# A change to a kernel

A Trainium2 kernel in Tile for eight cores. Each change is traced through the code before it is run; then its result is given, and at the end why.

## The inputs

From the reference program:

~~~python
kernel_name = 'mk_metaformer_d1_conv_nchw128_r4_de9199'
_drawn_inputs = setup_float32
def setup_float32(seed: int=0):
    np.random.seed(seed)
    _w = jnp.asarray
    def _rec_inputs():
        import jax
        import jax.numpy as jnp
        _gk = jax.random.key(0)
        x = -7.109e-05 + 0.9999 * jax.random.normal(jax.random.fold_in(_gk, 1), (8, 32, 64, 64), jnp.float32)
        return x
    x = _rec_inputs()
    def _L0_conv_setup():
        import jax, jax.numpy as jnp
        import numpy as np
        HEADS = 4
        DIM_HEAD = 32
        LN_EPS = 1e-05
        key = jax.random.key(0)
        k1, k2, k3 = jax.random.split(key, 3)
        B, C, T, F = (8, 32, 64, 64)
        hidden = HEADS * DIM_HEAD
        x = jax.random.normal(k1, (B, C, T, F), dtype=jnp.float32)
        w_qkv = jax.random.normal(k2, (hidden * 3, C), dtype=jnp.float32) * (1.0 / np.sqrt(C))
        b_qkv = jnp.zeros((hidden * 3,), dtype=jnp.float32)
        w_out = jax.random.normal(k3, (C, hidden), dtype=jnp.float32) * (1.0 / np.sqrt(hidden))
        b_out = jnp.zeros((C,), dtype=jnp.float32)
        g_ln = jnp.ones((C,), dtype=jnp.float32)
        return {'x': x, 'w_qkv': w_qkv, 'b_qkv': b_qkv, 'w_out': w_out, 'b_out': b_out, 'g_ln': g_ln}
    _L0_conv_all = _L0_conv_setup()
    _L0_conv_in = {k: v for k, v in _L0_conv_all.items() if k in ('w_qkv', 'b_qkv', 'w_out', 'b_out', 'g_ln')}
    del _L0_conv_all
    def _L0_ffn_setup():
        import jax, jax.numpy as jnp
        import numpy as np
        B, N, D, C, E, K = (8, 2048, 32, 32, 8, 2)
        key = jax.random.key(0)
        k0, k1, k2 = jax.random.split(key, 3)
        x = jax.random.normal(k0, (B, N, D), dtype=jnp.float32)
        router_w = jax.random.normal(k1, (D, E), dtype=jnp.float32) * 0.05
        router_b = jnp.zeros((E,), dtype=jnp.float32)
        expert_w = jax.random.normal(k2, (E, D, C), dtype=jnp.float32) * (1.0 / np.sqrt(D))
        expert_b = jnp.zeros((E, C), dtype=jnp.float32)
        return {'x': x, 'router_w': router_w, 'router_b': router_b, 'expert_w': expert_w, 'expert_b': expert_b}
    _L0_ffn_all = _L0_ffn_setup()
    _L0_ffn_in = {k: v for k, v in _L0_ffn_all.items() if k in ('router_w', 'router_b', 'expert_w', 'expert_b')}
    del _L0_ffn_all
    return {'x': x, 'L0_conv_w_qkv': _L0_conv_in['w_qkv'], 'L0_conv_b_qkv': _L0_conv_in['b_qkv'], 'L0_conv_w_out': _L0_conv_in['w_out'], 'L0_conv_b_out': _L0_conv_in['b_out'], 'L0_conv_g_ln': _L0_conv_in['g_ln'], 'L0_ffn_router_w': _L0_ffn_in['router_w'], 'L0_ffn_router_b': _L0_ffn_in['router_b'], 'L0_ffn_expert_w': _L0_ffn_in['expert_w'], 'L0_ffn_expert_b': _L0_ffn_in['expert_b']}
def setup_float32(seed=0):
    import zlib
    import numpy as np
    out = dict(_drawn_inputs(seed))
    spreads = {'L0_conv_b_qkv': (0.0, 2.0),
     'L0_conv_b_out': (0.0, 0.1),
     'L0_conv_g_ln': (1.0, 0.2),
     'L0_ffn_router_b': (0.0, 0.1),
     'L0_ffn_expert_b': (0.0, 0.1)}
    factors = {'L0_conv_w_qkv': 8.0, 'L0_conv_w_out': 8.0}
    for name, (base, spread) in spreads.items():
        noise = np.random.default_rng([zlib.crc32(name.encode()), seed]).standard_normal(out[name].shape)
        drawn = base * np.exp(spread * noise) if base else spread * noise
        out[name] = jnp.asarray(drawn.astype(out[name].dtype))
    for name, factor in factors.items():
        out[name] = (out[name] * factor).astype(out[name].dtype)
    return out
def setup_inputs():
    return {k: jnp.asarray(v).astype(jnp.bfloat16) for k, v in setup_float32(0).items()}
~~~

## The kernel

This version passes the check below. Lines that stand in the diff are not repeated here, as marked.

~~~python
import numpy as np
import ml_dtypes
import concourse.bass as bass
from concourse import mybir
from concourse.libnrt import logical_to_physical_core_id, PhysicalAddress
from concourse.replica_groups import get_dma_mask_from_physical
F32 = mybir.dt.float32
F32R = mybir.dt.float32r
BF = mybir.dt.bfloat16
I32 = mybir.dt.int32
ACT = mybir.ActivationFunctionType
ALU = mybir.AluOpType
AX = mybir.AxisListType
ENG = mybir.EngineType
LN_EXP_SET = 6
NORM2_LIMIT = 160.0
def input_shard_spec():
    return {"x": (("core_a", "core_b", "hbm"), None, None, None)}
def kernel(tc, ins, outs):
    nc = tc.nc
    x_d = ins["x"]
    wqkv, bqkv = ins["L0_conv_w_qkv"], ins["L0_conv_b_qkv"]
    wout, bout, gln = ins["L0_conv_w_out"], ins["L0_conv_b_out"], ins["L0_conv_g_ln"]
    rw, rb = ins["L0_ffn_router_w"], ins["L0_ffn_router_b"]
    ew, eb = ins["L0_ffn_expert_w"], ins["L0_ffn_expert_b"]
    out = outs[0]
    p = np.arange(128)
    eye = np.eye(128)
    bdg = (p[:, None] // 32 == p[None, :] // 32).astype(np.float64)
    cen = eye - bdg / 32.0
    gm = (p[:, None] // 32 == np.arange(4)[None, :]).astype(np.float64)
    z = np.zeros((128, 44))
    for i in range(44):
        if i % 16 >= 12:
            z[:, i] = gm[:, i % 16 - 12]
    last = (p % 32 == 31).astype(np.float64)[:, None]
    sel = np.zeros((128, 4, 128))
    for t in range(4):
        for g in range(4):
# ... lines 40 to 52 stand in the diff
        nc.vector.memset(wz[:], 0.0)
        xv = x_d[:, :, :, :].rearrange("b c (g t) f -> (b g) c (t f)", g=4)
        x = P.tile([128, 1024], BF, name="x")
        cb = P.tile([128, NCB], BF, name="cb")
        nc.sync.dma_start(out=x[:, 0:512], in_=xv[:, :, 0:512])
        nc.scalar.dma_start(out=cb[:], in_=cb_d[:, :])
        wb3 = P.tile([128, 3, 33], BF, name="wb3")
        nc.sync.dma_start(out=x[:, 512:1024], in_=xv[:, :, 512:1024])
        nc.scalar.dma_start(out=wb3[:, :, 0:32], in_=wqkv[:, :].rearrange("(s p) c -> p s c", s=3))
        nc.sync.dma_start(out=wb3[:, :, 32:33], in_=bqkv[:].rearrange("(s p) -> p s", s=3).unsqueeze(2))
        won = P.tile([32, 128], BF, name="won")
        nc.sync.dma_start(out=won[:], in_=wout[:, :])
        sel = P.tile([128, 4, 128], BF, name="sel")
        nc.sync.dma_start(out=sel[:].rearrange("p a b -> p (a b)"), in_=se_d[:, :])
# ... lines 67 to 72 stand in the diff
        rwr = P.tile([128, 8], BF, name="rwr")
        nc.sync.dma_start(out=rwr[:], in_=rw[:, :].unsqueeze(0).to_broadcast([4, 32, 8]))
        rbt = P.tile([128, 8], BF, name="rbt")
        nc.sync.dma_start(out=rbt[:], in_=rb[:].unsqueeze(0).to_broadcast([128, 8]))
        ebr = P.tile([32, 32], BF, name="ebr")
        nc.sync.dma_start(out=ebr[:], in_=eb[:, :].unsqueeze(0).to_broadcast([4, 8, 32]))
        ewr = P.tile([128, 8, 32], BF, name="ewr")
        for g in range(4):
            nc.gpsimd.dma_start(out=ewr[32 * g:32 * g + 32, :, :], in_=ew[:, :, :].rearrange("e d c -> d e c"))
        eps1 = P.tile([128, 1], F32, name="eps1")
        nc.vector.memset(eps1[:], 1e-6)
        eps2 = P.tile([128, 1], F32, name="eps2")
        nc.vector.memset(eps2[:], 1e-5)
        onec = P.tile([128, 1], BF, name="onec")
        nc.vector.memset(onec[:], 1.0)
        xt = P.tile([128, 32, 32], BF, name="xt")
# ... lines 89 to 107 stand in the diff
        nc.tensor.matmul(vas[0], bdgb, sq[:, parts[0]], start=True, stop=True)
        nc.tensor.matmul(xcs[2][:], cenb, x[:, parts[2]], start=True, stop=True)
        nc.tensor.matmul(vas[1], bdgb, sq[:, parts[1]], start=True, stop=True)
        nc.vector.tensor_copy(wr[:], wb3[:, 0:2, 0:32].unsqueeze(2).to_broadcast([128, 2, 4, 32]))
        tp = PC.tile([128, 2, 128], BF, name="pt")
        for i in range(2):
            nc.tensor.transpose(tp[:, i, :], wr[:, i].rearrange("p g c -> p (g c)"), ident)
# ... lines 115 to 121 stand in the diff
            nc.scalar.activation(ln[:], vas[i], ACT.Ln, bias=eps1[:, 0:1])
            rs = W.tile([128, w], F32, name="rs%d" % w)
            nc.scalar.activation(rs[:], ln[:], ACT.Exp, scale=-0.5)
            if i == 0:
                nc.vector.tensor_copy(wT[:], tp[:])
            if i == 1:
                bqf = P.tile([128, 1], F32, name="bqf")
                nc.vector.tensor_copy(bqf[:], wb3[:, 0, 32:33])
            nc.vector.tensor_tensor(xl[:, s], xcs[i][:, 0:w], rs[:], ALU.mult)
        wqT, wkT = wT[:, 0, :], wT[:, 1, :]
        bocg = P.tile([128, 1], F32, name="bocg")
        boc = bocg[:, 0:1]
        glf = P.tile([128, 1], F32, name="glf")
        wvr = P.tile([128, 4, 32], BF, name="wvr")
        gx = P.tile([128, 4, 33], BF, name="gx")
        nc.gpsimd.tensor_copy(gx[:, :, 32:33], lastb.unsqueeze(1).to_broadcast([128, 4, 1]))
        nc.gpsimd.tensor_tensor(wvr[:, :, 0:31], wb3[:, 2, 0:31].unsqueeze(1).to_broadcast([128, 4, 31]),
# ... lines 139 to 162 stand in the diff
        wos = P.tile([128, 1], F32, name="wos")
        woc = P.tile([128, 32], F32, name="woc")
        wom = P.tile([128, 4, 32], BF, name="wom")
        rk = P.tile([128, 1], F32, name="rk")
        mo = P.tile([128, 32], BF, name="mo")
        def grp(g):
            return slice(32 * g, 32 * g + 32)
        def true_max():
            ones = P.tile([128, 128], BF, name="ones")
            nc.vector.memset(ones[:], 1.0)
            mk8 = P.tile([128, 8], F32, name="mk8")
            for g in range(4):
                for h in range(2):
                    kc = PB.tile([128, 512], F32, name="b")
                    nc.tensor.matmul(kc[:], wkT[grp(g), :], xl[grp(g), halves[h]], start=True, stop=True)
                    nc.vector.reduce_max(mk8[:, 2 * g + h:2 * g + h + 1], kc[:], AX.X)
            mk = P.tile([128, 1], BF, name="mk")
            nc.vector.reduce_max(mk[:], mk8[:], AX.X)
            mkp = PB.tile([1, 128], F32, name="b")
            nc.tensor.matmul(mkp[:], mk[:], ident, start=True, stop=True)
            nmk = P.tile([128, 128], BF, name="nmk")
            nc.vector.memset(nmk[:], 0.0)
            nc.vector.tensor_scalar(nmk[0:1, :], mkp[:], -1.0, None, ALU.mult)
            bqp = PB.tile([1, 128], BF, name="b")
            nc.tensor.transpose(bqp[:], wb3[:, 0, 32:33], ident)
            bqr = P.tile([128, 128], BF, name="bqr")
            nc.vector.memset(bqr[:], 0.0)
            nc.vector.tensor_copy(bqr[0:1, :], bqp[:])
            mq = P.tile([128, 8, 4, 4], BF, name="mq")
            nmq = P.tile([128, 1024], BF, name="nmq")
            nc.vector.memset(nmq[:], 0.0)
            for hh in range(2):
                for g in range(4):
                    qp = PB.tile([128, 4, 128], F32, name="b")
                    nc.tensor.matmul(qp[:], ones[:], bqr[:].unsqueeze(1).to_broadcast([128, 4, 128]), start=True, stop=False)
                    for t in range(4):
                        b = 128 * (4 * hh + t)
                        nc.tensor.matmul(qp[:, t, :], xl[grp(g), b:b + 128], wqT[grp(g), :], start=False, stop=t == 3)
                    nc.vector.reduce_max(mq[:, 4 * hh:4 * hh + 4, g, :], qp[:].rearrange("p t (h d) -> p t h d", d=32), AX.X)
            for h in range(2):
                mqp = PB.tile([16, 512], BF, name="b")
                for t in range(4):
                    nc.tensor.transpose(mqp[:, 128 * t:128 * t + 128],
                                        mq[:, 4 * h + t].rearrange("p g h -> p (g h)"), ident)
                nc.vector.tensor_scalar(nmq[0:16, halves[h]], mqp[:], -1.0, None, ALU.mult)
            return ones, nmk, nmq
        def q_exp(h, g2, nmq):
            s = halves[h]
            qc = PA.tile([128, 2, 512], F32, name="a")
            if nmq is not None:
                for i in range(2):
                    nc.tensor.matmul(qc[:, i, :], sel[:, 2 * g2 + i, :], nmq[:, s], start=True, stop=False)
            for i in range(2):
                g = 2 * g2 + i
# ... lines 217 to 223 stand in the diff
                                     qe[:, g, 512 * h + 128 * t:512 * h + 128 * t + 128], start=t == 0, stop=t == 3)
            return sp
        def q_ln(sp):
            lq = W.tile([128, 128], F32, name="lq")
            nc.scalar.activation(lq[:], sp[:], ACT.Ln)
            return lq
        def q_recip(lq):
            rq = W.tile([128, 128], BF, name="rq")
            nc.scalar.activation(rq[:], lq[:], ACT.Exp, scale=-1.0)
            return rq
        def q_spread(g2, rq):
            rp = PA.tile([128, 2, 512], F32, name="a")
            for t in range(4):
                for i in range(2):
                    g = 2 * g2 + i
                    nc.tensor.matmul(rp[:, i, 128 * t:128 * t + 128], sel[grp(g), t, :], rq[grp(g), :], start=True, stop=True)
            return rp
        def q_spread1(g2, rq):
            rp = [PB.tile([128, 512], F32, name="b") for _ in range(2)]
            for t in range(4):
                for i in range(2):
                    g = 2 * g2 + i
                    nc.tensor.matmul(rp[i][:, 128 * t:128 * t + 128], sel[grp(g), t, :], rq[grp(g), :], start=True, stop=True)
            return rp
        def q_norm1(h, g, rp):
            nc.vector.tensor_tensor(qn[:, g, halves[h]], rp[:], qe[:, g, halves[h]], ALU.mult)
        def q_norm(h, g2, rp):
            g = slice(2 * g2, 2 * g2 + 2)
            nc.vector.tensor_tensor(qn[:, g, halves[h]], rp[:], qe[:, g, halves[h]], ALU.mult)
        def k_exp(hh, g2, shift):
            kp = PA.tile([128, 2, 4, 128], F32, name="a")
            if shift is not None:
                ones, nmk = shift
                for i in range(2):
                    nc.tensor.matmul(kp[:, i], ones[:], nmk[:].unsqueeze(1).to_broadcast([128, 4, 128]), start=True, stop=False)
            for t in range(4):
                b = 128 * (4 * hh + t)
                for i in range(2):
                    g = 2 * g2 + i
                    nc.tensor.matmul(kp[:, i, t, :], xl[grp(g), b:b + 128], wkT[grp(g), :],
                                     start=shift is None, stop=shift is None or t == 3)
            ke = W.tile([128, 2, 4, 128], BF, name="ke")
            nc.scalar.activation(ke[:], kp[:], ACT.Exp)
            return ke
        def k_sums(pt, hh, g2, ke):
            for t in range(4):
                for i in range(2):
                    j = (2 * t + i) % 4
                    first = hh == 0 and g2 == 0 and t < 2
                    end = hh == 1 and g2 == 1 and t >= 2
                    nc.tensor.matmul(pt[grp(j), :], xt[:, 16 * hh + 4 * t + 2 * g2 + i, :], ke[:, i, t, :], start=first, stop=end)
        wsq = P.tile([128, 2, 33], BF, name="wsq")
        wsf = P.tile([128, 2, 33], F32, name="wsf")
        wn2 = P.tile([128, 2], F32, name="wn2")
        bad = P.tile([128, 2], BF, name="bad")
        flag = P.tile([1, 1], I32, name="flag")
        def bound():
            nc.vector.tensor_tensor(wsq[:], wb3[:, 0:2, :], coef, ALU.mult)
            nc.vector.tensor_tensor(wsf[:], wsq[:], wb3[:, 0:2, :], ALU.mult)
            nc.vector.reduce_sum(wn2[:], wsf[:], AX.X)
            nc.vector.tensor_scalar(bad[:], wn2[:], NORM2_LIMIT, None, ALU.is_ge)
            bdp = PB.tile([1, 1], F32, name="b")
            nc.tensor.matmul(bdp[:], onec[:], bad[:, 0:1], start=True, stop=False)
            nc.tensor.matmul(bdp[:], onec[:], bad[:, 1:2], start=False, stop=True)
            nc.vector.tensor_scalar(flag[:], bdp[:], 0.0, None, ALU.is_gt)
        def attention(shifts, first):
            shift, nmq = shifts
            q_exp(0, 0, nmq)
            q_exp(0, 1, nmq)
            if first:
                xtp = PC.tile([128, 32, 32], BF, name="pt")
                for t in range(4):
                    nc.tensor.transpose(xtp[:, 4 * t:4 * t + 4, :].rearrange("p g c -> p (g c)"),
                                        xl[:, 128 * t:128 * t + 128], ident)
                nc.vector.tensor_copy(xt[:, 0:16, 0:31], xtp[:, 0:16, 0:31])
            ke00 = k_exp(0, 0, shift)
            if first:
                for t in range(4, 8):
                    nc.tensor.transpose(xtp[:, 4 * t:4 * t + 4, :].rearrange("p g c -> p (g c)"),
                                        xl[:, 128 * t:128 * t + 128], ident)
                nc.vector.tensor_copy(xt[:, 16:32, 0:31], xtp[:, 16:32, 0:31])
                wtp = PB.tile([128, 32], BF, name="b")
                nc.tensor.transpose(wtp[:], won[:], ident[0:32, 0:32])
            ke01 = k_exp(0, 1, shift)
            sp = q_sums(0)
            lq = q_ln(sp)
            rq = q_recip(lq)
            if first:
                nc.vector.reduce_sum(wos[:], wtp[:], AX.X)
                nc.vector.tensor_scalar(wos[:], wos[:], -1.0 / 32.0, None, ALU.mult)
                nc.vector.tensor_scalar(woc[:], wtp[:], wos[:, 0:1], 32.0 ** -0.5 / 4096.0, ALU.add, ALU.mult)
                nc.vector.tensor_tensor(wom[:], woc[:].unsqueeze(1).to_broadcast([128, 4, 32]),
                                        gmb.unsqueeze(2).to_broadcast([128, 4, 32]), ALU.mult)
            pt = PC.tile([128, 128], F32, name="pt")
            k_sums(pt, 0, 0, ke00)
            if first:
                bound()
            ke10 = k_exp(1, 0, shift)
            ra, rb = q_spread1(0, rq)
            if first:
# ... lines 324 to 329 stand in the diff
            ke11 = k_exp(1, 1, shift)
            ra, rb = q_spread1(1, rq)
            if first:
                bp = PB.tile([128, 1], F32, name="b")
                nc.tensor.matmul(bp[:], cenb, bog[:, 0:1], start=True, stop=True)
            k_sums(pt, 1, 0, ke10)
            q_norm1(0, 2, ra)
            q_exp(1, 0, nmq)
            k_sums(pt, 1, 1, ke11)
            nc.vector.tensor_copy(pts[:], pt[:])
            q_norm1(0, 3, rb)
            if first:
                nc.vector.tensor_copy(bocg[:, 0:1], bp[:])
            mp = PB.tile([128, 33], F32, name="b")
            for h in range(4):
                nc.tensor.matmul(mp[grp(h), :], pts[:, grp(h)], gx[:, h, :], start=True, stop=True)
            q_exp(1, 1, nmq)
            nc.vector.reciprocal(rk[:], mp[:, 32:33])
            nc.vector.tensor_scalar(mo[:], mp[:, 0:32], rk[:, 0:1], None, ALU.mult)
        attention((None, None), True)
        need = nc.values_load(flag[0:1, 0:1], engines=(ENG.PE, ENG.Activation, ENG.DVE), min_val=0, max_val=1)
        with tc.If(need, preferred_fallthrough_block=False):
# ... lines 352 to 365 stand in the diff
                    nc.tensor.matmul(self.op[grp(g), :], mo[:], qn[:, g, self.s], start=True, stop=True)
            def square2(self):
                self.sq2 = W.tile([128, 512], BF, name="sq2")
                nc.scalar.activation(self.sq2[:], self.op[:], ACT.Square, bias=boc)
            def var2(self):
                self.va = PB.tile([128, 512], F32, name="b")
                nc.tensor.matmul(self.va[:], bdgb, self.sq2[:], start=True, stop=True)
            def ln2(self):
                self.ln = W.tile([128, 512], F32, name="ln512")
                nc.scalar.activation(self.ln[:], self.va[:], ACT.Ln, bias=eps2[:, 0:1])
            def exp2(self):
                self.rs = W.tile([128, 512], F32, name="rs512")
                nc.scalar.activation(self.rs[:], self.ln[:], ACT.Exp, scale=-0.5)
            def norm2(self):
                nc.vector.scalar_tensor_tensor(tmp[:, self.s], self.op[:], boc, self.rs[:], ALU.add, ALU.mult)
            def center(self):
                self.tc = PB.tile([128, 512], F32, name="b")
                nc.tensor.matmul(self.tc[:], cenb, x[:, self.s], start=True, stop=False)
                nc.tensor.matmul(self.tc[:], cgr[:], tmp[:, self.s], start=False, stop=True)
# ... lines 385 to 400 stand in the diff
                self.r3 = W.tile([128, 4, 4], F32, name="r3")
                nc.scalar.activation(self.r3[:], l3[:], ACT.Exp, scale=-0.5)
            def experts(self, u):
                y = [PA.tile([128, 2, 2, 256], F32, name="a") for _ in range(2)]
# ... lines 405 to 412 stand in the diff
                nc.scalar.copy(ys[:, k:k + 2].rearrange("p t (g c) -> p g t c", g=4)[:, 2 * g2:2 * g2 + 2], y[:])
            def scores(self):
                lr = W.tile(G, F32, name="lr")
                nc.vector.tensor_tensor(lr[:], self.lv[:, :, 0:32].rearrange("p t (g e) -> p t g e", e=8),
                                        self.r3[:].unsqueeze(3).to_broadcast(G), ALU.mult)
                self.lg = W.tile(G, F32, name="lg")
                nc.vector.tensor_tensor(self.lg[:], lr[:], rbt[:].unsqueeze(1).unsqueeze(2).to_broadcast(G), ALU.add)
            def tops(self):
                self.mx = W.tile([128, 4, 4, 8], F32, name="mx")
                for t in range(4):
                    for g in range(4):
                        nc.vector.max(self.mx[:, t, g, :], self.lg[:, t, g, :])
            def shifted(self):
                m1, m2 = self.mx[:, :, :, 0:1], self.mx[:, :, :, 1:2]
                self.dd = W.tile([128, 4, 4, 9], F32, name="dd")
# ... lines 428 to 434 stand in the diff
            def gates(self):
# ... lines 436 to 456 stand in the diff
        class Chunk:
            def __init__(self, s):
                self.s, self.w = s, s.stop - s.start
            def residual(self):
# ... lines 461 to 468 stand in the diff
                    nc.tensor.matmul(self.fp[:, 128 * i:128 * i + 128], zt[:, k, :].rearrange("p (m e) -> p m e", e=8)[:, :, e],
                                     ident, start=False, stop=last and e == 7)
            def finish(self):
# ... lines 472 to 559 stand in the diff
            for arm in tc.SwitchCoreId([ENG.Pool], n=128):
                rank = arm.logical % 8
                base = arm.logical - rank
                me = arm.pa.phys
                if rank:
                    to = logical_to_physical_core_id(base)
                    pa = PhysicalAddress.from_phys(to)
                    for i in range(len(chunks)):
                        cc.remote_dma(recv[i][:, rank, :], fin[i][:], remote_sem=cc.sems[i], pid=pa.pnc,
                                      routing_id=pa.rid, dma_engine_mask=get_dma_mask_from_physical(me, to))
                else:
                    n = sum(bin(get_dma_mask_from_physical(logical_to_physical_core_id(base + r), me)).count("1")
                            for r in range(1, 8))
                    cc.wait_entry_barrier(synchronizes=[r[:] for r in recv])
                    for i in range(len(chunks)):
                        cc.wait_inc(cc.sems[i], n, acquire=[recv[i][:]])
        ov = out[:, :, :, :].rearrange("b c (g t) f -> g c b (t f)", g=4)
        with tc.If(pid == 0):
            for i, s in enumerate(chunks):
                nc.sync.dma_start(out=ov[:, :, 0, s], in_=fin[i][:])
                for g in range(4):
                    nc.sync.dma_start(out=ov[g, :, 1:8, s], in_=recv[i][grp(g), 1:8, :])
~~~

## The check

Each version is built for the chip and then run in the instruction-level simulator with its race detector on. The run must end, and the outputs must be finite and agree with the reference within bounds. A version can fail by a data race, a semaphore race, a deadlock, NaN or inf, wrong values, a read of memory that it has not written, or a refusal by the build. The simulator fills memory that was never written with NaN and refuses most reads of bytes that still belong to an earlier tile. Tile gives a tile its slot at its first write; tiles of one tag take their slots in the order in which the code first writes them, while other ready work may be reordered; a deadlock over slots is found when the kernel is built.

## Change 1, to the kernel above

~~~diff
--- before.py
+++ after.py
@@ -40,13 +40,14 @@
             sel[32 * g + 4 * t + p // 32, t, p] = 1.0
     coef = np.ones((128, 2, 33))
     coef[:, 0, 32], coef[:, 1, 32] = 6.0 / 38.4, 0.0
-    consts = np.concatenate([cen, bdg / 32.0, eye, gm, z, last, coef.reshape(128, 66)], axis=1)
+    egm = (p[:, None] // 8 == np.arange(4)[None, :]).astype(np.float64)
+    consts = np.concatenate([cen, bdg / 32.0, eye, gm, z, last, coef.reshape(128, 66), egm], axis=1)
     NCB = consts.shape[1]
     cb_d = nc.inline_tensor(consts.astype(ml_dtypes.bfloat16), name="cst_b")
     se_d = nc.inline_tensor(sel.reshape(128, 512).astype(ml_dtypes.bfloat16), name="cst_e")
     with tc.sbuf_pool(name="per", bufs=1) as P, tc.sbuf_pool(name="wk", bufs=3) as W, \
-            tc.psum_pool(name="pa", bufs=2) as PA, tc.psum_pool(name="pb", bufs=3) as PB, \
-            tc.psum_pool(name="pc", bufs=1) as PC:
+            tc.psum_pool(name="pa", bufs=2) as PA, tc.psum_pool(name="pb", bufs=2) as PB, \
+            tc.psum_pool(name="pc", bufs=1) as PC, tc.psum_pool(name="pd", bufs=1) as PD:
         nc.scalar.add_instruction(mybir.InstLoadActFuncSet(
             name=nc.get_next_instruction_name(), act_func_set_id=LN_EXP_SET, ins=[], outs=[]))
         wz = P.tile([128, 512], BF, name="wz")
@@ -67,6 +68,7 @@
         cenb, bdgb, ident = (cb[:, 128 * i:128 * i + 128] for i in range(3))
         gmb, zb, lastb = cb[:, 384:388], cb[:, 388:432], cb[:, 432:433]
         coef = cb[:, 433:499].rearrange("p (s c) -> p s c", s=2)
+        egmb = cb[0:32, 499:503]
         bog = P.tile([128, 2], BF, name="bog")
         nc.sync.dma_start(out=bog[:, 0:1], in_=bout[:].unsqueeze(0).unsqueeze(2).to_broadcast([4, 32, 1]))
         nc.sync.dma_start(out=bog[:, 1:2], in_=gln[:].unsqueeze(0).unsqueeze(2).to_broadcast([4, 32, 1]))
@@ -89,19 +91,22 @@
         nc.gpsimd.memset(xt[:, :, 31:32], 1.0)
         order = tc.manual_schedule(engines={ENG.PE, ENG.Activation, ENG.DVE})
         order.__enter__()
-        wd = PA.tile([128, 1024], F32, name="a")
-        for _ in range(5):
-            nc.tensor.matmul(wd[:, 0:512], wz[:, 0:128], wz[:], start=True, stop=True)
+        wd = PD.tile([128, 512], F32, name="wd")
+        def warm(n):
+            for _ in range(n):
+                nc.tensor.matmul(wd[:], wz[:, 0:128], wz[:], start=True, stop=True)
+        warm(5)
         xl = P.tile([128, 1024], BF, name="xl")
         wT = P.tile([128, 2, 128], BF, name="wT")
         wr = P.tile([128, 2, 4, 32], BF, name="wr")
         halves = [slice(0, 512), slice(512, 1024)]
         parts = [slice(0, 256), slice(256, 512), slice(512, 1024)]
         sq = P.tile([128, 1024], BF, name="sq")
-        xcs = [PB.tile([128, 512], F32, name="b") for _ in range(3)]
+        xcs = [PB.tile([128, 512], F32, name="b") for _ in range(2)]
         va0 = PA.tile([128, 2, 512], F32, name="a")
         va1 = PA.tile([128, 1024], F32, name="a")
         vas = [va0[:, 0, 0:256], va0[:, 1, 0:256], va1[:, 0:512]]
+        xcs.append(va1[:, 512:1024])
         for i in range(2):
             nc.tensor.matmul(xcs[i][:, 0:256], cenb, x[:, parts[i]], start=True, stop=True)
             nc.scalar.activation(sq[:, parts[i]], xcs[i][:, 0:256], ACT.Square)
@@ -115,7 +120,9 @@
         xcb = P.tile([128, 512], BF, name="xcb")
         nc.vector.tensor_copy(xcb[:], xcs[2][:])
         nc.vector.tensor_tensor(sq[:, parts[2]], xcb[:], xcb[:], ALU.mult)
+        warm(4)
         nc.tensor.matmul(vas[2], bdgb, sq[:, parts[2]], start=True, stop=True)
+        warm(5)
         for i, s in enumerate(parts):
             w = s.stop - s.start
             ln = W.tile([128, w], F32, name="ln%d" % w)
@@ -139,24 +146,22 @@
                                 wb3[:, 2, 31:32].unsqueeze(1).to_broadcast([128, 4, 31]), ALU.subtract)
         nc.gpsimd.tensor_copy(wvr[:, :, 31:32], wb3[:, 2, 32:33].unsqueeze(1).to_broadcast([128, 4, 1]))
         nc.gpsimd.tensor_copy(glf[:], bog[:, 1:2])
+        rww = P.tile([128, 288], BF, name="rww")
+        nc.gpsimd.tensor_tensor(rww[:, 0:32].rearrange("p (g e) -> p g e", g=4), rwr[:].unsqueeze(1).to_broadcast([128, 4, 8]),
+                                gmb.unsqueeze(2).to_broadcast([128, 4, 8]), ALU.mult)
+        nc.gpsimd.tensor_copy(rww[:, 32:288].rearrange("p (o e) -> p o e", e=8), ewr[:].rearrange("p e o -> p o e"))
         cgr = P.tile([128, 128], F32R, name="cgr")
         nc.gpsimd.tensor_scalar(cgr[:], cenb, glf[:, 0:1], None, ALU.mult)
         gmn = P.tile([128, 4], BF, name="gmn")
         nc.gpsimd.tensor_scalar(gmn[:], gmb, 1.0 / 32.0, None, ALU.mult)
-        rwb = P.tile([128, 4, 8], F32R, name="rwb")
-        nc.gpsimd.tensor_tensor(rwb[:], rwr[:].unsqueeze(1).to_broadcast([128, 4, 8]),
-                                gmb.unsqueeze(2).to_broadcast([128, 4, 8]), ALU.mult)
-        wall = P.tile([128, 32, 8], F32R, name="wall")
-        nc.gpsimd.tensor_copy(wall[:], ewr[:].rearrange("p e o -> p o e"))
         dgr = P.tile([128, 128], F32R, name="dgr")
         nc.gpsimd.tensor_scalar(dgr[:], ident, glf[:, 0:1], None, ALU.mult)
-        gmt = P.tile([32, 4], BF, name="gmt")
-        nc.gpsimd.tensor_copy(gmt[:], ident[0:32, 0:32].rearrange("p (g e) -> p g e", e=8)[:, :, 0])
-        for i in range(1, 8):
-            nc.gpsimd.tensor_tensor(gmt[:], gmt[:], ident[0:32, 0:32].rearrange("p (g e) -> p g e", e=8)[:, :, i], ALU.add)
         ebd = P.tile([32, 4, 32], BF, name="ebd")
         nc.gpsimd.tensor_tensor(ebd[:], ebr[:].unsqueeze(1).to_broadcast([32, 4, 32]),
-                                gmt[:].unsqueeze(2).to_broadcast([32, 4, 32]), ALU.mult)
+                                egmb.unsqueeze(2).to_broadcast([32, 4, 32]), ALU.mult)
+        cwx = P.tile([128, 288], BF, name="cwx")
+        cwl = P.tile([128, 32], BF, name="cwl")
+        cwt = P.tile([128, 288], F32R, name="cwt")
         qe = P.tile([128, 4, 1024], BF, name="qe")
         qn = P.tile([128, 4, 1024], BF, name="qn")
         pts = P.tile([128, 128], BF, name="pts")
@@ -217,7 +222,7 @@
                 nc.tensor.matmul(qc[:, i, :], wqT[grp(g), :], xl[grp(g), s], start=nmq is None, stop=True)
             nc.scalar.activation(qe[:, 2 * g2:2 * g2 + 2, s], qc[:], ACT.Exp, bias=bqf[:, 0:1])
         def q_sums(h):
-            sp = PB.tile([128, 128], F32, name="b")
+            sp = (PC.tile([128, 128], F32, name="pt") if h else PB.tile([128, 128], F32, name="b"))
             for t in range(4):
                 for g in range(4):
                     nc.tensor.matmul(sp[grp(g), :], zb[:, 12 - 4 * t:44 - 4 * t],
@@ -324,6 +329,11 @@
                 gxp = PB.tile([128, 128], F32, name="b")
                 nc.tensor.matmul(gxp[:], wvr[:].rearrange("p j c -> p (j c)"), wom[:].rearrange("p h c -> p (h c)"), start=True, stop=True)
                 nc.vector.tensor_copy(gx[:, :, 0:32], gxp[:].rearrange("p (h c) -> p h c", h=4))
+                cwp = PB.tile([128, 288], F32, name="b")
+                nc.tensor.matmul(cwp[:], cenb, rww[:], start=True, stop=True)
+                nc.vector.tensor_copy(cwx[:], cwp[:])
+                nc.vector.tensor_tensor(cwl[:], cwp[:, 0:32], cwx[:, 0:32], ALU.subtract)
+                nc.vector.tensor_scalar(cwt[:], cwp[:], glf[:, 0:1], None, ALU.mult)
             k_sums(pt, 0, 1, ke01)
             q_norm1(0, 0, ra)
             q_norm1(0, 1, rb)
@@ -352,14 +362,13 @@
             ones, nmk, nmq = true_max()
             attention(((ones, nmk), nmq), False)
         tmp = P.tile([128, 1024], F32R, name="tmp")
-        tcs = P.tile([128, 1024], F32R, name="tcs")
         gT = P.tile([32, 1024], BF, name="gT")
         ys = P.tile([128, 8, 1024], BF, name="ys")
         zt = P.tile([128, 8, 1024], BF, name="zt")
         G = [128, 4, 4, 8]
         class Half:
-            def __init__(self, h):
-                self.h, self.s = h, halves[h]
+            def __init__(self, h, eng):
+                self.h, self.s, self.eng = h, halves[h], eng
             def proj(self):
                 self.op = PB.tile([128, 512], F32, name="b")
                 for g in range(4):
@@ -385,16 +394,16 @@
             def square3(self):
                 self.sq3 = W.tile([128, 512], BF, name="sq3")
                 nc.scalar.activation(self.sq3[:], self.tc[:], ACT.Square)
-            def keep(self):
-                nc.vector.tensor_copy(tcs[:, self.s], self.tc[:])
             def logits(self):
                 self.lv = PC.tile([128, 4, 36], F32, name="pt")
                 for t in range(4):
-                    c = slice(128 * t, 128 * t + 128)
-                    nc.tensor.matmul(self.lv[:, t, 32:36], self.sq3[:, c], gmn[:], start=True, stop=True)
+                    c = slice(512 * self.h + 128 * t, 512 * self.h + 128 * t + 128)
+                    nc.tensor.matmul(self.lv[:, t, 0:32], x[:, c], cwx[:, 0:32], start=True, stop=False)
+                    nc.tensor.matmul(self.lv[:, t, 0:32], x[:, c], cwl[:], start=False, stop=False)
+                    nc.tensor.matmul(self.lv[:, t, 0:32], tmp[:, c], cwt[:, 0:32], start=False, stop=True)
+            def var3(self):
                 for t in range(4):
-                    b = slice(512 * self.h + 128 * t, 512 * self.h + 128 * t + 128)
-                    nc.tensor.matmul(self.lv[:, t, 0:32], tcs[:, b], rwb[:].rearrange("p g e -> p (g e)"), start=True, stop=True)
+                    nc.tensor.matmul(self.lv[:, t, 32:36], self.sq3[:, 128 * t:128 * t + 128], gmn[:], start=True, stop=True)
             def dev3(self):
                 l3 = W.tile([128, 4, 4], F32, name="l3")
                 nc.scalar.activation(l3[:], self.lv[:, :, 32:36], ACT.Ln, bias=eps2[:, 0:1])
@@ -405,8 +414,10 @@
                 for k in range(2):
                     for g in range(4):
                         b = 512 * self.h + 128 * (2 * u + k)
-                        nc.tensor.matmul(y[g // 2][:, g % 2, k, :], tcs[grp(g), b:b + 128],
-                                         wall[grp(g)].rearrange("p o e -> p (o e)"), start=True, stop=True)
+                        nc.tensor.matmul(y[g // 2][:, g % 2, k, :], x[grp(g), b:b + 128], cwx[grp(g), 32:288], start=True, stop=False)
+                    for g in range(4):
+                        b = 512 * self.h + 128 * (2 * u + k)
+                        nc.tensor.matmul(y[g // 2][:, g % 2, k, :], tmp[grp(g), b:b + 128], cwt[grp(g), 32:288], start=False, stop=True)
                 return y
             def copy(self, u, g2, y):
                 k = 4 * self.h + 2 * u
@@ -428,7 +439,7 @@
                 nc.vector.tensor_tensor(self.dd[:, :, :, 8:9], m2, m1, ALU.subtract)
                 nc.vector.tensor_tensor(self.dd[:, :, :, 0:8], self.lg[:], m1.to_broadcast(G), ALU.subtract)
                 self.k2 = W.tile(G, F32, name="k2")
-                nc.vector.tensor_tensor(self.k2[:], self.lg[:], m2.to_broadcast(G), ALU.is_ge)
+                self.eng.tensor_tensor(self.k2[:], self.lg[:], m2.to_broadcast(G), ALU.is_ge)
             def exps(self):
                 self.ex = W.tile([128, 4, 4, 9], F32, name="ex")
                 nc.scalar.activation(self.ex[:], self.dd[:], ACT.Exp)
@@ -436,21 +447,21 @@
                 dn = W.tile([128, 4, 4], F32, name="dn")
                 nc.vector.tensor_scalar(dn[:], self.ex[:, :, :, 8], 1.0, None, ALU.add)
                 em = W.tile(G, F32, name="em")
-                nc.vector.tensor_tensor(em[:], self.ex[:, :, :, 0:8], self.k2[:], ALU.mult)
+                self.eng.tensor_tensor(em[:], self.ex[:, :, :, 0:8], self.k2[:], ALU.mult)
                 nc.vector.reciprocal(dn[:], dn[:])
                 dr = W.tile([128, 4, 4], F32, name="dr")
                 nc.vector.tensor_tensor(dr[:], dn[:], self.r3[:], ALU.mult)
                 self.gr = W.tile(G, BF, name="gr")
                 nc.vector.tensor_tensor(self.gr[:], em[:], dr[:].unsqueeze(3).to_broadcast(G), ALU.mult)
                 self.gt = W.tile(G, BF, name="gt")
-                nc.gpsimd.tensor_tensor(self.gt[:], em[:], dn[:].unsqueeze(3).to_broadcast(G), ALU.mult)
+                self.eng.tensor_tensor(self.gt[:], em[:], dn[:].unsqueeze(3).to_broadcast(G), ALU.mult)
             def times(self, t, eng):
                 k = 4 * self.h + t
                 eng.tensor_tensor(zt[:, k, :].rearrange("p (g o e) -> p g o e", g=4, e=8),
                                   ys[:, k, :].rearrange("p (g o e) -> p g o e", g=4, e=8),
                                   self.gr[:, t].unsqueeze(2).to_broadcast([128, 4, 32, 8]), ALU.mult)
             def turn(self):
-                self.gtp = PB.tile([32, 512], BF, name="b")
+                self.gtp = PC.tile([32, 512], BF, name="pt")
                 for t in range(4):
                     nc.tensor.transpose(self.gtp[:, 128 * t:128 * t + 128], self.gt[:, t].rearrange("p g e -> p (g e)"), ident)
                 nc.scalar.copy(gT[:, self.s], self.gtp[:])
@@ -461,8 +472,8 @@
                 self.fp = PB.tile([128, self.w], F32, name="b")
                 nc.tensor.matmul(self.fp[:], ident, x[:, self.s], start=True, stop=False)
                 nc.tensor.matmul(self.fp[:], dgr[:], tmp[:, self.s], start=False, stop=False)
-            def bias(self):
-                nc.tensor.matmul(self.fp[:], ebd[:].rearrange("p g c -> p (g c)"), gT[:, self.s], start=False, stop=False)
+            def bias(self, last=False):
+                nc.tensor.matmul(self.fp[:], ebd[:].rearrange("p g c -> p (g c)"), gT[:, self.s], start=False, stop=last)
             def add(self, i, last=False):
                 k = self.s.start // 128 + i
                 for e in range(8):
@@ -472,88 +483,98 @@
                 f = P.tile([128, self.w], BF, name="fin%d" % self.s.start)
                 nc.scalar.copy(f[:], self.fp[:])
                 return f
-        chunks = [slice(0, 512), slice(512, 768), slice(768, 1024)]
+        chunks = [slice(256 * i, 256 * i + 256) for i in range(4)]
         recv = [P.tile([128, 8, c.stop - c.start], BF, name="recv%d" % c.start) for c in chunks]
-        A, B = Half(0), Half(1)
-        X, Y, Z = (Chunk(c) for c in chunks)
+        A, B = Half(0, nc.gpsimd), Half(1, nc.vector)
+        C = [Chunk(c) for c in chunks]
         A.proj()
         A.square2()
         sp = q_sums(1)
+        warm(2)
         A.var2()
         lq = q_ln(sp)
+        A.ln2()
         rq = q_recip(lq)
-        A.ln2()
         A.exp2()
+        warm(1)
         r0 = q_spread(0, rq)
         r1 = q_spread(1, rq)
+        A.norm2()
+        warm(3)
         q_norm(1, 0, r0)
-        A.norm2()
         A.center()
         A.square3()
-        A.keep()
+        A.logits()
         q_norm(1, 1, r1)
-        A.logits()
+        warm(1)
+        A.var3()
         A.dev3()
+        y0 = A.experts(0)
+        warm(1)
         B.proj()
+        A.copy(0, 0, y0[0])
+        A.scores()
         B.square2()
+        A.tops()
         B.var2()
-        ya, yb = A.experts(0)
-        A.scores()
-        A.tops()
         B.ln2()
+        A.copy(0, 1, y0[1])
+        y1 = A.experts(1)
+        warm(2)
         B.exp2()
         A.shifted()
         A.exps()
-        A.copy(0, 0, ya)
         B.norm2()
         B.center()
+        B.logits()
+        B.square3()
         A.gates()
-        A.copy(0, 1, yb)
-        ya, yb = A.experts(1)
-        B.square3()
-        B.keep()
+        B.var3()
+        B.dev3()
         A.times(0, nc.vector)
-        A.times(1, nc.gpsimd)
-        A.copy(1, 0, ya)
-        B.logits()
-        B.dev3()
-        A.copy(1, 1, yb)
-        A.turn()
-        A.times(2, nc.vector)
-        A.times(3, nc.vector)
-        ya, yb = B.experts(0)
-        X.residual()
-        X.add(0)
-        X.add(2)
-        X.bias()
-        X.add(3)
-        X.add(1, True)
+        A.times(1, nc.vector)
+        A.copy(1, 0, y1[0])
+        A.copy(1, 1, y1[1])
+        y0 = B.experts(0)
+        warm(2)
+        C[0].residual()
+        C[0].add(0)
         B.scores()
         B.tops()
-        B.copy(0, 0, ya)
-        B.copy(0, 1, yb)
-        ya, yb = B.experts(1)
+        C[0].add(1)
+        A.turn()
+        B.copy(0, 0, y0[0])
+        C[0].bias(True)
         B.shifted()
         B.exps()
-        B.copy(1, 0, ya)
-        B.copy(1, 1, yb)
+        fin = [C[0].finish()]
+        A.times(2, nc.gpsimd)
+        B.copy(0, 1, y0[1])
+        y1 = B.experts(1)
+        A.times(3, nc.vector)
+        C[1].residual()
+        C[1].bias()
+        C[1].add(1)
         B.gates()
-        fin = [X.finish()]
+        C[1].add(0, True)
+        B.copy(1, 0, y1[0])
         B.times(0, nc.vector)
+        B.copy(1, 1, y1[1])
         B.times(1, nc.vector)
-        B.times(3, nc.gpsimd)
+        fin.append(C[1].finish())
         B.times(2, nc.vector)
+        B.times(3, nc.vector)
+        C[2].residual()
+        C[2].add(0)
         B.turn()
-        Y.residual()
-        Z.residual()
-        Y.add(0)
-        Y.bias()
-        Y.add(1, True)
-        Z.bias()
-        Z.add(0)
-        fin.append(Y.finish())
-        Z.add(1, True)
-        fin.append(Z.finish())
+        C[2].add(1)
+        C[2].bias(True)
+        C[3].residual()
+        C[3].bias()
+        C[3].add(0)
+        fin.append(C[2].finish())
+        C[3].add(1, True)
+        fin.append(C[3].finish())
         order.__exit__(None, None, None)
         pid = nc.sync.partition_id()
         with tc.collective(replica_groups=[list(range(8))], shared_outs=[r[:] for r in recv], sems=len(chunks)) as cc:
~~~

### Trace

1. Hunks in order.
- Constants: `egm` adds four columns to `cb`, so NCB goes from 499 to 503. Pools: `PB` goes from three buffers to two, and a new `PD` has one.
- `egmb` is a view of `cb[0:32, 499:503]`.
- Warm-up: `wd` moves from tag "a" to `PD`, and `warm(n)` is added. `xcs` now has two PB tiles plus `va1[:, 512:1024]`.
- `warm(4)` and `warm(5)` go around the third variance matmul.
- `rww`, `cwx`, `cwl` and `cwt` replace `rwb` and `wall`, and `egmb` replaces `gmt`.
- `q_sums(1)` takes tag "pt" in PC.
- `cwp` (tag "b") and four DVE operations follow `gxp`.
- `tcs` and `keep` go. `Half` takes an engine. `logits` and `experts` read `x` and `tmp`. `var3` is split off. `k2`, `em` and `gt` go to `self.eng`. `gtp` moves to PC. `bias` takes `last`.
- There are four chunks of 256, and the tail order is rewritten.

2. Do the PSUM banks fit? A PA tile is 1024 fp32, 4 KiB, two banks, and two buffers make four. PB gives two, PC one, PD one. The total is 8 of 8, so a third PB bank does not exist in this version. The space is exact and legal.

3. Constants: the widths are 128*3 + 4 + 44 + 1 + 66 = 499, so `egm` sits at 499:503. Row p of it is one for g = p // 8, the same mask `gmt` built. `cb` is sized by `NCB` and its DMA fills all of it. Nothing unwritten is read.

4. Start-up slots. `xcs[0]` and `xcs[1]` take both PB slots. `va0` and `va1` take the PA slots, which `wd` no longer uses. `xcs[2]` is the second bank of `va1` and `vas[2]` the first, so one start=True cannot clear the other's bits. The copy into `xcb` reads bank two while the variance goes to bank one. The last readers of `xcs[0:2]` are the DVE `xl` multiplies, which precede every later PB tile. `wd` has no reader, and its writer is PE alone on `wz`, set by `memset`.

5. With two PB slots, can every tile of tag "b" be placed? The engines run under `tc.manual_schedule(engines={ENG.PE, ENG.Activation, ENG.DVE})`, so for PE, ACT and DVE the written order is taken as the issue order. In `attention(..., True)` the first PB writes are: `wtp`, `sp` of `q_sums(0)`, `bdp` in `bound()`, then `rp[0]` and `rp[1]` of `q_spread1(0, rq)`, then `gxp`, then `cwp`.
- `wtp` takes the slot of `xcs[0]`, released by the `xl` multiply.
- `sp` takes that of `xcs[1]`, likewise released.
- `bdp` needs `wtp` free. Its last reader is `nc.vector.tensor_scalar(woc[:], wtp[:], ...)`, written earlier. Closed.
- `ra` needs `sp` free, and `q_ln` on ACT read it earlier. Closed.
- `rb` needs `bdp` free. Its reader is the `flag` operation inside `bound()`, written earlier. Closed.

6. Next is `gxp`. It needs the slot of `ra`, because `ra` and `rb` now hold both. Which line frees `ra`? Only `q_norm1(0, 0, ra)`, a DVE `tensor_tensor` of `rp` and `qe`. The printed order in the hunk is: the matmul into `gxp`; `nc.vector.tensor_copy(gx[:, :, 0:32], gxp[:]...)`; the `cwp` matmul and its three DVE reads; `k_sums(pt, 0, 1, ke01)`; only then `q_norm1(0, 0, ra)` and `q_norm1(0, 1, rb)`.

7. The waits by engine. PE stands at `nc.tensor.matmul(gxp[:], ...)`, waiting for DVE to finish `q_norm1(0, 0, ra)`. DVE's next operation is the copy out of `gxp`, waiting for that PE matmul. `q_norm1(0, 0, ra)` stands behind that copy on the same DVE queue, which the Trainium skill's PSUM page calls strict FIFO. So the matmul waits for `q_norm1`, `q_norm1` for the copy, and the copy for the matmul: a cycle. The release of `rb` is `q_norm1(0, 1, rb)`, also later.

8. Was there slack before? With three slots, `wtp`, `sp`, `bdp` are followed by `ra`, `rb`, `gxp`, and `gxp` takes the slot of `bdp`, already read. The third slot is what allowed `gxp` beside live `ra` and `rb`. Could tags be distinct? All these tiles carry `name="b"`, and one bank each for the many PB variables would not fit in eight banks, so the name is the shared tag. The branch is a Python `if first`, true for the main call, so it is always traced.

9. Could the cycle be escaped by reordering DVE? Moving `q_norm1` ahead of the `gx` copy would free the slot, but both are DVE instructions inside the manual order, which `order.__exit__` closes only after the last `finish`.

10. The rest of `attention`. `q_spread1(1)` follows the first two `q_norm1`. `bp` needs the second `ra`, freed by `q_norm1(0, 2, ra)`, which has no DVE operation on `bp` before it, so PE only stalls. `mp` needs the second `rb`, freed by `q_norm1(0, 3, rb)`, written earlier. These two are acyclic, unlike `gxp`.

11. The tail. PB goes `A.op`, `A.va`, `A.tc` (after `A.norm2`), `B.op` (after `A.ln2`), `B.va` (after `A.square3`), `B.tc` (after `B.norm2`), then the four `fp` tiles, of which `C[2]` follows `C[0].finish()` and `C[3]` follows `C[1].finish()`. In PC, `sp`, `A.lv`, `B.lv`, and the two `gtp` tiles each follow the last reader of the one before; `A.turn` comes after `B.scores`. PA: `A.experts(1)` follows both copies of `y0`. All close.

12. Arithmetic. `cen` is symmetric, so x times `cen·rww` plus tmp times `glf·(cen·rww)` equals the old centred product; `cwl` restores rounding for the router. In `experts` each g pair lies in separate banks of `y`, and the k = 0 accumulation ends before k = 1 starts in that bank, so no start flag cuts an open group. bf16 pairs with bf16, F32R with F32R. `nc.gpsimd` operands `lg`, `mx`, `ex`, `k2`, `em` and `dn` are SBUF tiles. Values would hold if the program could run.

13. Weighing: one fault, met on every schedule that keeps the written DVE order, at the first write of `gxp` with both PB slots held by `ra` and `rb`. The forecast is that the build reports a deadlock over the slots of tag "b". The remaining doubt is only whether the manual order is strict on DVE.

Verdict before the run: it deadlocks (chance of passing: 6 in 100).

### Result

The version was refused by the build.

~~~text
AssertionError: tensor_tensor on nc.gpsimd: is_ge with in0 dt.float32, in1 dt.float32 and out dt.float32 has no Pool-engine datapath: with a floating-point out the Pool engine runs only pow, or add, subtract and mult on floating-point inputs (neuron-cc: NCC_IBIR766 "the Pool engine only supports pow/add/subtract/mult for float TensorTensor", or NCC_IXCG966 / NCC_IXCG083 when in0 is a 32- or 64-bit integer); use nc.vector.tensor_tensor
~~~

## Trying a fix

The message refuses a Pool `tensor_tensor` with `is_ge`, float32 inputs and a float32 out; in a `tensor_tensor` with a floating-point out Pool takes only pow, or add, subtract and mult on float inputs. The change made the `k2` line `self.eng.tensor_tensor(...)`, and `A` is `Half(0, nc.gpsimd)`, so `A.shifted()` brings it up; step 12 checked only where the operands lie. As a `tensor_tensor`, the compare must run on DVE. The other `self.eng` lines, `em` and `gt`, use `mult` and may stay. The refusal comes before slots are placed, so steps 6 and 7 still stand: with `PB` at two, `gxp` needs a slot while `ra` and `rb` hold both. That needs the reads of `gxp` and `cwp` written before `q_spread1(0, rq)`. A third `PB` bank would exceed the eight banks, so the spread moves.

~~~diff
--- before.py
+++ after.py
@@ -325,5 +325,4 @@
                 bound()
             ke10 = k_exp(1, 0, shift)
-            ra, rb = q_spread1(0, rq)
             if first:
                 gxp = PB.tile([128, 128], F32, name="b")
@@ -335,4 +334,5 @@
                 nc.vector.tensor_tensor(cwl[:], cwp[:, 0:32], cwx[:, 0:32], ALU.subtract)
                 nc.vector.tensor_scalar(cwt[:], cwp[:], glf[:, 0:1], None, ALU.mult)
+            ra, rb = q_spread1(0, rq)
             k_sums(pt, 0, 1, ke01)
             q_norm1(0, 0, ra)
@@ -440,5 +440,5 @@
                 nc.vector.tensor_tensor(self.dd[:, :, :, 0:8], self.lg[:], m1.to_broadcast(G), ALU.subtract)
                 self.k2 = W.tile(G, F32, name="k2")
-                self.eng.tensor_tensor(self.k2[:], self.lg[:], m2.to_broadcast(G), ALU.is_ge)
+                nc.vector.tensor_tensor(self.k2[:], self.lg[:], m2.to_broadcast(G), ALU.is_ge)
             def exps(self):
                 self.ex = W.tile([128, 4, 4, 9], F32, name="ex")
~~~

No Pool compare is left. Tag "b" now runs `wtp`, `sp`, `bdp`, `gxp`, `cwp`, `ra`, `rb`, and each takes a slot whose last read is written earlier; the bank total stays eight. `bp` still waits for `q_norm1(0, 2, ra)`, written later, but that operation waits for nothing after `bp`. The remaining risk is a manual order stricter than one per engine, or a value or build fault in the new `cwx` and `cwt` products. A pass is likely. Chance of passing: 81 in 100.

The patched version passed the check.

The pass confirms that no second refusal or slot deadlock remains in the patched version, which was not run on a chip. The `k2` hunk cures the refused operation. No run tested the two hunks that move `q_spread1(0, rq)` alone, so the cycle rests on the code. Moving the spread is also not the only order that would free the slots, as the try has it: by the printed order, `gxp` and `cwp` could instead be written after `q_norm1(0, 0, ra)` and `q_norm1(0, 1, rb)`. The patch gives up Pool for `A`'s `k2` and puts the `gxp` and `cwp` work ahead of the first spread. `em` and `gt` keep `self.eng`.

## Why change 1 failed

The deciding rule comes from the message: a Pool `tensor_tensor` with a floating-point output has a short list of operations, and a comparison is not on it, wherever its operands lie. Before the change the line read `nc.vector.tensor_tensor(self.k2[:], ...)`, so the compare ran on DVE for both halves.

On a chip. The build refuses this version, so no program exists and nothing reaches a chip.

The trace in hindsight. Step 12 fell short. It says "`nc.gpsimd` operands `lg`, `mx`, `ex`, `k2`, `em` and `dn` are SBUF tiles", which is true, but it checked only the memory, as if any ALU operation were legal on Pool. Step 1 noted that `k2` moved to `self.eng`, but no step asked which ALU operation went with it. Step 13 is therefore false where it counts "one fault" and leaves doubt only about the manual order, and the message it forecast was not the one given. The four DVE operations that step 1 lists after `gxp` are the three that the change adds and the copy into `gx`, which was there before.

Steps 6 and 7 forecast a cycle: `gxp` waits for `ra`, whose `q_norm1(0, 0, ra)` follows the `gx` copy on DVE. No run shows it, since the build refused the version before that on the `k2` compare. The patched version does not have that order, as its `gxp` and `cwp` precede `ra` and `rb`. Its pass neither shows the cycle nor rules it out. It does bear out step 10 on `bp`, which still stands before `q_norm1(0, 2, ra)` and built without a deadlock.

To carry over. When a change moves a `tensor_tensor` to `nc.gpsimd`, check its ALU operation with its dtypes as well as its memory: by this message, a float output on Pool allows pow, or add, subtract and mult on float inputs, and a comparison such as `is_ge` is refused.
